# A change to a kernel

A Trainium2 kernel in Tile for eight cores. Each change is traced through the code before it is run; then its result is given, and at the end why.

## The inputs

From the reference program:

~~~python
kernel_name = 'mk_macaron_d1_jaxref_r8_0d8d45'
~~~

The reference program's inputs, by name, type and shape, before any split over the cores:

~~~text
L0_attn_x: bfloat16 [2, 1024, 128]
L0_attn_Wq: bfloat16 [128, 128]
L0_attn_Wk: bfloat16 [128, 128]
L0_attn_Wv: bfloat16 [128, 128]
L0_ffn_Wqkv: bfloat16 [6, 128, 3072]
L0_ffn_q_scale: bfloat16 [6, 64]
L0_ffn_k_scale: bfloat16 [6, 64]
L0_ffn_Wo: bfloat16 [6, 1024, 128]
L0_ffn_ln_g: bfloat16 [6, 128]
L0_ffn_ln_b: bfloat16 [6, 128]
L0_ffn_W1: bfloat16 [6, 128, 682]
L0_ffn_b1: bfloat16 [6, 682]
L0_ffn_W2: bfloat16 [6, 341, 128]
L0_ffn_b2: bfloat16 [6, 128]
~~~

## The kernel

This version passes the check below. Parts that the changes do not touch are left out, as marked.

~~~python
DEBUG=1
import contextlib
import heapq
import random
import numpy as np
from concourse import bass, mybir
from concourse.bass_isa import ReduceOp
from concourse.kernels.custom_comms.mesh import tile_mesh_allgather_device
BF = mybir.dt.bfloat16
F32 = mybir.dt.float32
I32 = mybir.dt.int32
ACT = mybir.ActivationFunctionType
ALU = mybir.AluOpType
NOSYNC = mybir.DependencyInfo(mybir.DependencyClass.NoSync, mybir.DependencyReason.DATA)
NL = 6
C = 128
HX = 36
XW = HX + 2 * C
HK = 32
W1, W2 = C - 2, HK + C + 2
HB = HK + 4
NH = 16
DI = 341
NEG = -1e30
FLOOR = 1e-36
GROUPS = [list(range(8))]
A, B = 0, 1
def input_shard_spec():
    return {}
def _host_tables():
    half = np.arange(0, 64, 2, dtype=np.float64)
    inv_freq = 1.0 / 10000.0 ** (half / 64)
    base = (half + 0.4 * 64) / (1.4 * 64)
    t = np.arange(HK + 2 * C, dtype=np.float64)
    ang = inv_freq[:, None] * t[None, :]
    zeta = base[:, None] ** ((t[None, :] - 144.0) / 16.0)
    c, s = np.cos(ang), np.sin(ang)
    tabs = [c * zeta, s * zeta, c / zeta, s / zeta]
    return np.concatenate([np.tile(a, (4, 1))[:, None, :] for a in tabs], axis=1)
def _host_masks():
    j = np.arange(C)[:, None]
    a = np.arange(C)[None, :]
    own = np.where((a - j >= 0) & (a - j <= 32), 0.0, NEG)
    a32 = np.arange(32)[None, :]
    blk = np.where(a32 <= np.arange(32)[:, None], 0.0, NEG)
    ma = np.full((4, C, 4, 160), NEG)
    ma[:, :, :, :C] = own[None, :, None, :]
    for first in range(1, 4):
        for g in range(4):
            ma[first, 32 * g : 32 * g + 32, g, C:] = blk
    mb = np.concatenate([own, np.full((C, 32), NEG)], axis=1)
    mb[96:128, C:] = blk
    return np.stack([mb, mb], axis=1), ma
class Plan:
# ... lines 55 to 59 left out
    def add(self, eng, dur, fn, deps=(), acq=(), rel=()):
        alt = eng if isinstance(eng, dict) else {eng: dur}
        self.ops.append((alt, isinstance(eng, dict), fn, [d for d in deps if d is not None], acq, rel))
        return len(self.ops) - 1
    def tails(self):
        n = len(self.ops)
        tail = [0.0] * n
        for i in range(n - 1, -1, -1):
            alt, _, _, deps, _, _ = self.ops[i]
            tail[i] += min(alt.values())
            for d in deps:
                tail[d] = max(tail[d], tail[i] + self.HOP)
        return tail
    def improve(self, iters):
        n = len(self.ops)
        tails = self.tails()
        kind, first, l = [], 0, -1
        for i in range(n):
            if l + 1 < len(self.starts) and i == self.starts[l + 1]:
                first, l = i, l + 1
            kind.append((l >= 0, i - first))
        names = sorted(set(kind))
        off = dict.fromkeys(names, 0.0)
        rnd = random.Random(1)
        def order():
            return [off[k] - t for k, t in zip(kind, tails)]
        best = self.simulate(order())[0]
        for _ in range(iters):
            ks = [rnd.choice(names) for _ in range(rnd.choice((1, 1, 2, 4)))]
            old = {k: off[k] for k in ks}
            for k in ks:
                off[k] += rnd.gauss(0, 2)
            r = self.simulate(order())
            if r is not None and r[0] <= best:
                best = r[0]
            else:
                off.update(old)
        if DEBUG: print("SPAN", best, n)
        return order()
# ... lines 99 to 200 left out
def kernel(tc, ins, outs):
# ... lines 202 to 205 left out
    def inline(name, arr, dt=F32):
        return nc.inline_tensor(np.ascontiguousarray(arr.astype(mybir.dt.np(dt))), name=name)
    n2_np = np.zeros((128, 4, 128))
    rb_np = np.zeros((128, 4, 128))
# ... lines 210 to 213 left out
    sel_np = np.zeros((128, 3, HX + C - 1))
# ... lines 215 to 217 left out
    cparts = [np.concatenate([np.eye(128), np.full((128, 128), 1.0 / 128)], axis=1), np.eye(128) - 1.0 / 128, n2_np.reshape(128, 512), rb_np.reshape(128, 512), sel_np.reshape(128, 3 * (HX + C - 1))]
    cpack_np = np.concatenate(cparts, axis=1)
    offs = np.cumsum([0] + [p.shape[1] for p in cparts])
# ... lines 221 to 225 left out
    flag_d = inline("flag_tab", np.repeat(np.array([0.0, 1.0, 1.0, 1.0])[:, None, None], 128, axis=1))
# ... lines 227 to 230 left out
    ts = nc.vector.tensor_scalar
    with contextlib.ExitStack() as st:
        const = st.enter_context(tc.tile_pool(name="const", bufs=1))
        wpool = st.enter_context(tc.tile_pool(name="weights", bufs=1))
        stg = st.enter_context(tc.tile_pool(name="stage", bufs=1))
        res = st.enter_context(tc.tile_pool(name="res", bufs=2))
        wk = st.enter_context(tc.tile_pool(name="work", bufs=1))
        wk2 = st.enter_context(tc.tile_pool(name="work2", bufs=2))
        wkg = st.enter_context(tc.tile_pool(name="workg", bufs=4))
        wkr = st.enter_context(tc.tile_pool(name="workr", bufs=8))
        wkq = st.enter_context(tc.tile_pool(name="workq", bufs=4))
        ps_a = st.enter_context(tc.tile_pool(name="ps_a", bufs=4, space=PS))
        ps_s = st.enter_context(tc.tile_pool(name="ps_s", bufs=1, space=PS))
        sbank = [ps_s.tile([128, 2, 512], F32, name=f"sb{i}") for i in range(2)]
        def psum(shape, name, dt=F32, tag="a"):
            return ps_a.tile(shape, dt, name=name, tag=tag)
        nc.scalar.preload_act_table_set("natural_log_exp_and_others")
# ... lines 248 to 257 stand in the diff
        nc.sync.dma_start(out=x_tok[0:HX, 2, :], in_=x_flat[bass.ds(halo_start, HX), :])
        cpack = const.tile([128, cpack_np.shape[1]], BF, name="cpack_b")
        nc.scalar.dma_start(out=cpack[:, 0 : offs[2]], in_=cpack_d[:, 0 : offs[2]])
        ident = cpack[:, 0:128]
        onesm = cpack[:, 128:256]
        cmat = cpack[:, offs[1] : offs[2]]
        n2sel = cpack[:, offs[2] : offs[3]].rearrange("p (g c) -> p g c", g=4)
        rbsel = cpack[:, offs[3] : offs[4]].rearrange("p (g c) -> p g c", g=4)
        sel3 = cpack[:, offs[4] : offs[5]].rearrange("p (j c) -> p j c", j=3)
        flag = const.tile([128, 1], F32, name="flag")
        nc.gpsimd.dma_start(out=flag[:], in_=flag_d[bass.ds(pid % 4, 1), :, :].rearrange("o p s -> (o p) s"))
        wqk, wv, wo, w1, w2, raw = [], [], [], [], [], [None] * NL
        for l in range(NL):
            wqk.append(wpool.tile([128, 2, 4, 2, 128], BF, name=f"wqk{l}"))
            wv.append(wpool.tile([128, 1024], BF, name=f"wv{l}"))
            wo.append(wpool.tile([128, 8, 128], BF, name=f"wo{l}"))
            w1.append(wpool.tile([128, 2, 384], BF, name=f"w1_{l}"))
            w2.append(wpool.tile([128, 3, 128], BF, name=f"w2_{l}"))
        def load_weights(l, then=lambda: None, rest=lambda: None):
            raw[l] = stg.tile([128, 2048], BF, name="wqk_raw")
            for c in (1024, 0):
                nc.sync.dma_start(out=raw[l][:, c : c + 1024], in_=ins["L0_ffn_Wqkv"][l, :, c : c + 1024])
            then()
            nc.sync.dma_start(out=wv[l][:], in_=ins["L0_ffn_Wqkv"][l, :, 2048:3072])
# ... lines 282 to 288 left out
        def prep_wqk(e, l, i, g):
            c = i * 1024 + g * 256
            (nc.vector if e == "DVE" else nc.gpsimd).tensor_copy(
                wqk[l][:, i, g, :, :].rearrange("p s (h d) -> p s h d", h=4),
                raw[l][:, c : c + 256].rearrange("p (h s d) -> p s h d", h=4, s=2),
            )
        prow = const.tile([18, 128], BF, name="prow")
        qrow = const.tile([24, 128], BF, name="qrow")
        for i, nm in enumerate(["L0_ffn_q_scale", "L0_ffn_k_scale"]):
            for hf in range(2):
                r = (i * 2 + hf) * 6
                nc.scalar.dma_start(out=qrow[r : r + 6, 0:32], in_=ins[nm][:, hf * 32 : hf * 32 + 32])
        tabs_f = wk.tile([128, 4, HK + 2 * C], F32, name="tabs_f", tag="big")
        maskb = const.tile([128, 2, 160], BF, name="maskb")
# ... lines 303 to 306 left out
        def load_rest():
            nc.sync.dma_start(out=maskb[:], in_=maskb_d[:, :, :])
            for i, nm in enumerate(["L0_ffn_b2", "L0_ffn_ln_g", "L0_ffn_ln_b"]):
                nc.sync.dma_start(out=prow[6 * i : 6 * i + 6, :], in_=ins[nm][:, :])
            nc.sync.dma_start(out=cpack[:, offs[4] :], in_=cpack_d[:, offs[4] :])
        load_weights(0, load_tables, load_rest)
        wat0 = const.tile([128, 3, 128], BF, name="wat")
        for i, nm in enumerate(["L0_attn_Wq", "L0_attn_Wk", "L0_attn_Wv"]):
            nc.sync.dma_start(out=wat0[:, i, :], in_=ins[nm][:, :])
        maska = const.tile([128, 4, 160], BF, name="maska")
        nc.gpsimd.dma_start(out=maska[:], in_=maska_d[bass.ds(pid % 4, 1), :, :, :].rearrange("o p s q -> (o p) s q"))
        b1l = const.tile([128, NL, 2, 128], BF, name="b1l")
# ... lines 319 to 322 left out
        vt = [[const.tile([128, NH, 65], BF, name=f"vt{c}{k}") for k in range(2)] for c in range(2)]
        vhs = [const.tile([128, 4, 65], BF, name=f"vh{k}") for k in range(2)]
        kfb = const.tile([128, 2, 7, HK], BF, name="kfb")
        nc.vector.memset(kfb[:], 0.0)
        xzb = const.tile([128, 640], BF, name="xz")
        nc.vector.memset(xzb[:], 0.0)
        tiny = const.tile([128, 1], F32, name="tiny")
        nc.vector.memset(tiny[:], 1e-36)
        epst = const.tile([128, 1], F32, name="epst")
# ... lines 332 to 337 left out
        lnk = const.tile([128, 1], F32, name="lnk")
        nc.vector.memset(lnk[:], float(10.0 * np.log(2.0)))
        blnsel = const.tile([128, NL, 130], BF, name="blnsel")
        nc.vector.memset(blnsel[:], 0.0)
        rs_all = const.tile([128, 2 * NL * 2, NH], F32, name="rs_all")
# ... lines 343 to 353 left out
        xt = const.tile([128, HX + 2 * C], BF, name="xt")
        for j, (o, n) in enumerate([(HX, 128), (HX + 128, 128), (0, HX)]):
            tp = psum([128, 128], "tp", BF)
            nc.tensor.transpose(tp[:, 0:n], x_tok[0:n, j, :], ident[0:n, 0:n])
            nc.vector.tensor_copy(xt[:, o : o + n], tp[:, 0:n])
        def norm_b(src):
            x = res.tile([128, XW], F32, name="x2")
            xc, y = layer_norm(src, C)
            if raw[0] is not None:
                for g in range(4):
                    for i in (1, 0):
                        prep_wqk("DVE", 0, i, g)
                raw[0] = None
            tt(x[:, HX + C :], xc[:], y[:, 0:C], op=ALU.mult)
            return x
        def plan_norm_a(add, x, src, stage):
            T = {}
            c0 = 0 if stage == 0 else HX
            n = HX + C - c0
# ... lines 373 to 375 left out
            def xsq():
                T["sq"] = wk.tile([128, HX + C], BF, name="lnsqa")
# ... lines 378 to 381 left out
            def lnv():
                T["y"] = wk.tile([128, HX + C], F32, name="rstda")
# ... lines 384 to 386 left out
            def scale():
                tt(x[:, c0 : HX + C], T["xc"][:], T["y"][:, 0:n], op=ALU.mult)
                if stage == 0:
                    ts(x[:, 0:HX], x[:, 0:HX], flag[:, 0:1], None, op0=ALU.mult)
            def exchange():
                T["ev"] = halo_send(x[:, XW - HX :])
            def receive():
                ts(x[:, 0:HX], T["ev"][:, bass.ds((vpid + 7) % 8, 1), :].rearrange("p o f -> p (o f)"), flag[:, 0:1], None, op0=ALU.mult)
            h = None
            if stage == 1:
                h = add("CC", 1.9, exchange)
                h = add("DVE", 0.1, receive, [h])
# ... lines 399 to 403 left out
            return [add("DVE", 0.35, scale, [a], rel=("a",)), h]
        x_first = norm_b(xt[:, HX + C :])
        pcol = const.tile([128, 128], F32, name="pcol")
        nqs = const.tile([128, 24], F32, name="nqs")
        bq = const.tile([128, 2, NL], F32, name="bq")
        aqs = const.tile([128, 24], F32, name="aqs")
        bqb = const.tile([128, NL], BF, name="bqb")
        mrow = const.tile([NL, 1], F32, name="mrow")
        mdiag = const.tile([128, NL], BF, name="mdiag")
        def plan_params(add, st8):
# ... lines 414 to 420 left out
            def scales():
                nc.vector.tensor_copy(pcol[:, 64:88], t["q"][:, 0:24])
                ts(nqs[:], pcol[:, 64:88], -1.0, None, op0=ALU.mult)
            a = add("DVE", 0.25, repeat)
            a = add("PE", 0.1, turn_scales, [a], acq=("a",))
            sc = st8["scales"] = add("DVE", 0.2, scales, [a], rel=("a",))
# ... lines 427 to 429 left out
            def columns():
                nc.vector.tensor_copy(pcol[:, 0:18], t["p"][:, 0:18])
                for l in range(NL):
                    nc.vector.tensor_copy(blnsel[:, l, 34:35], pcol[:, 12 + l : 13 + l])
            def pairs():
# ... lines 435 to 437 left out
                tt(bqb[:], bq[:, 0, :], bq[:, 1, :], op=ALU.mult)
            def rows():
                t["m"] = psum([128, 128], "pt", BF)
                nc.tensor.transpose(t["m"][0:NL, :], bqb[:], ident)
            def largest():
                nc.vector.tensor_reduce(mrow[:], t["m"][0:NL, :], axis=mybir.AxisListType.X, op=ALU.max)
                nc.vector.memset(mdiag[:], 0.0)
                ts(mdiag[0:NL, :], ident[0:NL, 0:NL], mrow[:, 0:1], None, op0=ALU.mult)
            def spread():
                t["b"] = psum([128, NL], "pmb")
                mm(t["b"][:], lhsT=ones[:], rhs=mdiag[:], start=True, stop=True)
            def bound():
                nc.vector.tensor_reduce(shift[:, 0:1], t["b"][:], axis=mybir.AxisListType.X, op=ALU.max)
                ts(shift[:, 1:2], shift[:, 0:1], 300.0 / 8, None, op0=ALU.is_gt)
                ts(shift[:, 2:3], shift[:, 0:1], -1.03, 70.0 / 8, op0=ALU.mult, op1=ALU.add)
                tt(shift[:, 3:4], shift[:, 2:3], shift[:, 1:2], op=ALU.mult)
                ts(maska[:], maska[:], shift[:, 3:4], None, op0=ALU.add)
                ts(maskb[:], maskb[:], shift[:, 3:4], None, op0=ALU.add)
                nc.vector.memset(maskb[0:1, :, C:160], float(np.log(FLOOR) / 8))
            a = add("PE", 0.1, turn, [st8["dma_mask"]], acq=("a",))
            c = add("DVE", 0.7, columns, [a], rel=("a",))
            a = add("DVE", 0.2, pairs, [sc])
            a = add("PE", 0.1, rows, [a], acq=("a",))
            a = add("DVE", 0.4, largest, [a], rel=("a",))
            a = add("PE", 0.1, spread, [a], acq=("a",))
# ... lines 463 to 476 stand in the diff
            for j in range(3):
                mm(pb[l, part][:], lhsT=blnsel[:, l, 2 - j : 130 - j], rhs=w1[l][:, part, j * 128 : j * 128 + 128], start=(j == 0), stop=(j == 2))
        def prep_bias_add(l, part):
            nc.vector.tensor_copy(b1l[32:64, l, part, :], pb[l, part][32:64, :])
        tabs, tabb = [None] * NL, [None] * NL
        def new_tab(l):
            tabs[l] = const.tile([128, 2, 2, 2, HK + 2 * C], BF, name=f"tab{l}")
            tabb[l] = const.tile([128, 2, 2, HB], BF, name=f"tabb{l}")
        def prep_tab(e, l, i, k):
            r = (2 * i + (1 if k in (1, 3) else 0)) * 6 + l
            sc = nqs[:, r : r + 1] if k == 3 else pcol[:, 64 + r : 65 + r]
            dst, src = tabs[l][:, k // 2, i, k % 2, :], tabs_f[:, 2 * i + k // 2, :]
            if e == "ACT":
                nc.scalar.activation(dst, src, ACT.Copy, scale=sc)
            else:
                ts(dst, src, sc, None, op0=ALU.mult)
        def prep_tabb(l):
            nc.gpsimd.tensor_copy(tabb[l][:, :, :, 0 : HK + 2], tabs[l][:, :, 1, :, C:W2])
            nc.gpsimd.tensor_copy(tabb[l][:, :, :, HK + 2 :], tabs[l][:, :, 0, :, W2 - 2 : W2])
        def filler(tag):
            t = psum([128, 512], "fill", tag=tag)
            mm(t[:], lhsT=ident, rhs=cpack[:, 0:512], start=True, stop=True)
        BUFS = {"a": 4, "s0": 1, "s1": 1, "qk": 4, "sq": 2, "rot": 2, "rota": 8, "qf": 4, "rps": 4, "on": 4, "aTs": 4}
        def copy(e, dst, src):
            {"ACT": nc.scalar.copy, "DVE": nc.vector.tensor_copy, "POOL": nc.gpsimd.tensor_copy}[e](dst, src)
        def either(n):
            return {"ACT": 0.05 + n / 1200, "DVE": 0.09 + n / 960}
        ok = const.tile([128, 1], F32, name="ok")
        ok_all = const.tile([128, 8, 1], F32, name="ok_all")
        okc = const.tile([128, 1], BF, name="okc")
        cnti = const.tile([1, 1], I32, name="cnti")
        def first_pass(stage, safe):
            return stage == 0 and not safe
        def build(stage, x, src, safe):
            pl = Plan(BUFS)
# ... lines 512 to 528 stand in the diff
            for l in range(NL):
                pl.starts.append(len(pl.ops))
                plan_layer(pl, add, st8, stage, l, safe)
            if stage == 1 and not safe:
# ... lines 533 to 539 stand in the diff
                    with tc.collective(replica_groups=GROUPS, shared_outs=[ok_all[:]], sems=1) as cc:
                        inc = cc.remote_dma_broadcast_einops(ok_all[:], ok[:], remote_sem=cc.sems[0], repeat="R p f -> S p R f")
                        cc.wait_inc(cc.sems[0], inc, acquire=[ok_all[:]])
                def count():
                    nc.vector.tensor_reduce(okc[:], ok_all[:].rearrange("p r o -> p (r o)"), axis=mybir.AxisListType.X, op=ALU.min)
                def total():
                    st8["cnt"] = psum([1, 1], "cnt")
                    mm(st8["cnt"][:], lhsT=okc[:], rhs=ones[:, 0:1], start=True, stop=True)
                def whole():
                    nc.vector.tensor_copy(cnti[:], st8["cnt"][:])
                a = add("DVE", 1.4, in_range, st8["norms"])
                a = add("CC", 3.0, tell, [a])
# ... lines 552 to 558 stand in the diff
        def plan_layer(pl, add, st8, stage, l, safe):
            par = l % 2
            T = {}
            def begin():
                T["x"], T["xs"] = st8["x"], st8["xs"]
                T["x1"] = res.tile([128, XW], F32, name="x1")
# ... lines 565 to 575 stand in the diff
                return T["xs"][:, HK + c * C : HK + c * C + C]
            def plan_project(c):
                w = W1 if c == B else C
                wh = HB if c == B else HK
                t0 = W2 if c == B else HK
                o_dep = st8["xs", c] + [b0]
                h_dep = st8["xs", A] + [b0]
                last_n2 = st8.get(("done", l - 1)) if c == B else None
                adds = []
                for g in range(4):
                    def proj(g=g):
                        pt = T["pt", c, g] = psum([128, 2, 2, w], "proj", tag="a")
                        for i in range(2):
                            for s in range(2):
                                mm(pt[:, i, s, :], lhsT=wqk[l][:, i, g, s, :], rhs=T["xs"][:, t0 : t0 + w], start=True, stop=True)
                    def evac(e, g=g):
                        T["qk", c, g] = wkg.tile([128, 2, 2, w], BF, name="qk")
                        copy(e, T["qk", c, g][:], T["pt", c, g][:])
                    def sq(e, g=g):
                        q = T["sq", c, g] = wk2.tile([128, 2, 2, w], BF, name="sq")
                        if e == "ACT":
                            nc.scalar.activation(q[:], T["qk", c, g][:], ACT.Square)
                        else:
                            tt(q[:], T["qk", c, g][:], T["qk", c, g][:], op=ALU.mult)
                    def n2(g=g):
                        if g == 0:
                            T["n2", c] = psum([128, 2 * w + wh], "n2")
                        for s in range(2):
                            mm(T["n2", c][:, 0 : 2 * w], lhsT=n2sel[:, g, :], rhs=T["sq", c, g][:, :, s, :], start=(g == 0 and s == 0), stop=(g == 3 and s == 1))
                    def rot(g=g):
                        p = T["rot", c, g] = wk2.tile([128, 2, 4, w], BF, name="rot")
                        tt(
                            p[:],
                            T["qk", c, g][:].rearrange("p i s t -> p (i s) t").unsqueeze(1).broadcast_to([128, 2, 4, w]),
                            tabs[l][:, :, :, :, t0 : t0 + w].rearrange("p j i s t -> p j (i s) t"),
                            op=ALU.mult,
# ... lines 612 to 620 left out
                    d = add({"ACT": 0.48, "DVE": 0.335}, None, sq, [b], acq=("sq",))
                    last_n2 = add("PE", 0.27, n2, [d, last_n2] + ([st8["dma_n2"]] if first_pass(stage, safe) else []), acq=("a",) if g == 0 else (), rel=("sq",))
                    e = add("DVE", 0.6, rot, [b, d] + wdep.get("t", []), acq=("rot",), rel=("qk",))
                    adds.append(add("POOL", 1.1, addp, [e], acq=("rota",), rel=("rot",)))
                def projh():
                    ph = T["ph", c] = psum([128, 4, 2, wh], "projh", tag="a")
                    for g in range(4):
                        for s in range(2):
                            if c == A:
                                mm(ph[:, g, s, :], lhsT=wqk[l][:, 1, g, s, :], rhs=T["xs"][:, 0:HK], start=True, stop=True)
                            else:
                                mm(ph[:, g, s, 0 : HK + 2], lhsT=wqk[l][:, 1, g, s, :], rhs=T["xs"][:, C:W2], start=True, stop=True)
                                mm(ph[:, g, s, HK + 2 :], lhsT=wqk[l][:, 0, g, s, :], rhs=T["xs"][:, W2 - 2 : W2], start=True, stop=True)
                def khev(e):
                    T["kh", c] = wk.tile([128, 4, 2, wh], BF, name=f"kh{c}")
                    copy(e, T["kh", c][:], T["ph", c][:])
                def sqh():
                    T["sqh", c] = wk.tile([128, 4, 2, wh], BF, name=f"sqh{c}")
                    tt(T["sqh", c][:], T["kh", c][:], T["kh", c][:], op=ALU.mult)
                def n2h():
                    for g in range(4):
                        for s in range(2):
                            mm(T["n2", c][:, 2 * w :], lhsT=n2sel[:, g, :], rhs=T["sqh", c][:, g, s, :], start=(g == 0 and s == 0), stop=(g == 3 and s == 1))
                def roth():
                    q = T["roth", c] = wk.tile([128, 2, 4, 2, wh], BF, name=f"roth{c}")
                    for j in range(2):
                        tab = tabs[l][:, j, 1, :, 0:HK] if c == A else tabb[l][:, j, :, :]
                        tt(q[:, j, :, :, :], T["kh", c][:], tab.unsqueeze(1).broadcast_to([128, 4, 2, wh]), op=ALU.mult)
# ... lines 649 to 653 left out
                d = add("DVE", 0.2, sqh, [b])
                n2h_op = add("PE", 0.14, n2h, [d, last_n2])
                def ln():
                    T["lnt", c] = wk.tile([128, 2 * w + wh], F32, name=f"lnt{c}")
                    nc.scalar.activation(T["lnt", c][:], T["n2", c][:], ACT.Ln, scale=float(2.0**20), bias=tiny[:, 0:1])
# ... lines 659 to 661 left out
                def clamp():
                    ts(T["rb", c][:], T["rb", c][:], 1e12, None, op0=ALU.min)
                f = add("ACT", 0.385, ln, [n2h_op, st8["eload"]], rel=("a",))
                f = add("ACT", 0.43, ex, [f])
                f = add("DVE", 0.145, clamp, [f])
                e = add("DVE", 0.41, roth, [b] + wdep.get("tb" if c == B else "t", []))
# ... lines 668 to 672 left out
                def kfh():
                    if c == A:
                        T["kfh", c] = wk2.tile([128, 2, 4, HK], BF, name="kfh")
                    tt(T["kfh", c][:] if c == A else kfb[:, :, 3:7, :], T["pah", c][:, :, :, 0:HK].rearrange("p g s t -> p s g t"), T["rph", c][:, :, 0:HK].unsqueeze(1).broadcast_to([128, 2, 4, HK]), op=ALU.mult)
                    if c == B:
                        for i in range(2):
                            k = HK + 2 - 2 * i
                            tt(T["qf", c][:, :, i, :, 0:2], T["pah", c][:, :, :, k : k + 2], T["rph", c][:, :, k : k + 2].unsqueeze(2).broadcast_to([128, 4, 2, 2]), op=ALU.mult)
                r = add("PE", 0.07, rph, [f], acq=("a",))
                hop_ = r
                for g in range(4):
# ... lines 684 to 686 left out
                    def rps(e, g=g):
                        T["rps", c, g] = wkg.tile([128, 2, w], BF, name="rps")
                        copy(e, T["rps", c, g][:], T["rp", c, g][:])
                    def mul(g=g):
                        if c == B:
# ... lines 692 to 697 left out
                        tt(q, T["pa", c, g][:], T["rps", c, g][:].unsqueeze(2).broadcast_to([128, 2, 2, w]), op=ALU.mult)
                    r = add("PE", 0.13, rp, [f], acq=("a",))
                    r = add(either(256), None, rps, [r], acq=("rps",), rel=("a",))
                    mult[c, g] = add("DVE", 0.335, mul, [r, adds[g]], acq=("qf",) if c == A else (), rel=("rota", "rps"))
                kfh_op[c] = add("DVE", 0.335 if c == A else 0.55, kfh, [hop_, ah] + ([mult[c, 0]] if c == B else []), rel=("a",))
            def plan_v(c, deps):
                vd = []
                for hf in range(2):
                    def vmm(hf=hf):
                        T["pv", c, hf] = psum([128, 8, 64], "vps", tag="a")
                        mm(T["pv", c, hf][:], lhsT=own(c), rhs=wv[l][:, hf * 512 : hf * 512 + 512], start=True, stop=True)
                    def vev(e, hf=hf):
                        copy(e, vt[c][par][:, hf * 8 : hf * 8 + 8, 0:64], T["pv", c, hf][:])
# ... lines 711 to 713 left out
            def xz():
                nc.gpsimd.tensor_copy(xzb[:].rearrange("p (g c) -> p g c", c=160)[:, :, 0:HK], T["xs"][:, 0:HK].unsqueeze(1).broadcast_to([128, 4, HK]))
            def vhmm():
                T["pvh"] = psum([128, 4, 64], "vhps", tag="a")
                for g in range(4):
                    mm(T["pvh"][:], lhsT=xzb[:, g * C : g * C + C], rhs=wv[l][:, g * 256 : g * 256 + 256], start=(g == 0), stop=(g == 3))
            def vhev(e):
                copy(e, vhs[par][:, :, 0:64], T["pvh"][:])
            plan_project(B)
            plan_project(A)
            a_dep = st8["xs", A] + [b0]
            a_dep = a_dep + ([st8["dma_wv"]] if first_pass(stage, safe) else [])
            plan_v(A, a_dep)
            plan_v(B, a_dep + st8["xs", B])
# ... lines 728 to 730 left out
            vready[B] = vready[B] + vready[A]
            vready[A] = vready[A] + [vhd]
            idx = (stage * NL + l) * 2
            exps, dones, fdeps = [], {}, {}
            def plan_scores(c, gp, hp):
                def scores():
# ... lines 737 to 739 left out
                    qk = [T["qf", B][:, g] if c == B else T["qf", A, g] for g in groups]
                    for i in range(2):
                        mm(sb[:, i, 0:320], lhsT=ident, rhs=maska[:, 2 * gp : 2 * gp + 2, :] if c == A else maskb[:], start=True, stop=False)
                    for s in range(2):
                        for k, g in enumerate(groups):
                            for i, r, pos in heads:
                                kf = T["kfh", A][r, s, :, :] if c == A else kfb[r, s, g : g + 4, :]
# ... lines 747 to 751 left out
                def ex_true_max():
                    for i in range(2):
# ... lines 754 to 759 left out
                        nc.scalar.activation(pbuf[c][:, 2 * hp + i, 2 * gp : 2 * gp + 2, 0:160], t[:, 0, :, :], ACT.Exp, scale=8.0)
                def ex():
                    if safe:
                        return ex_true_max()
                    nc.scalar.activation(
                        pbuf[c][:, 2 * hp : 2 * hp + 2, 2 * gp : 2 * gp + 2, 0:160],
# ... lines 766 to 769 left out
                a = add("PE", 0.95, scores, [mult[c, 2 * gp], mult[c, 2 * gp + 1], kfh_op[c], st8.get("sp")], acq=(f"s{hp}",), rel=("qf", "qf") if c == A and hp == 1 else ())
# ... lines 771 to 773 left out
            def plan_values(c, g, e):
                def values():
                    o = T["o", c, g] = psum([128, 4, 65], "o")
                    if c == A:
                        mm(o[:], lhsT=tinyl[:], rhs=tinyr[:], start=True, stop=False)
                    for h in range(4):
                        mm(o[:, h, :], lhsT=pbuf[c][:, h, g, 0:C], rhs=vt[c][par][:, 4 * g + h, :], start=c == B, stop=False)
                        mm(o[:, h, :], lhsT=pbuf[c][:, h, g, C:256], rhs=vhs[par][:, h, :] if c == A else vt[A][par][:, 4 * g + h, :], start=False, stop=c == B or h == 3)
                def norm():
                    o = T["o", c, g]
                    rs = rs_all[:, idx + c, 4 * g : 4 * g + 4]
                    nc.vector.reciprocal(rs.unsqueeze(2), o[:, :, 64:65])
                    T["on", c, g] = wkg.tile([128, 4, 64], BF, name="on")
                    tt(T["on", c, g][:], o[:, :, 0:64], rs.unsqueeze(2).broadcast_to([128, 4, 64]), op=ALU.mult)
# ... lines 788 to 790 left out
                        nc.tensor.transpose(tp[:, q, :], T["on", c, g][:, 2 * q : 2 * q + 2, :].rearrange("p a d -> p (a d)"), ident)
                def tev(e):
                    T["aT", c, g] = wkg.tile([128, 2, C], BF, name="aTs")
                    copy(e, T["aT", c, g][:], T["tp", c, g][:])
# ... lines 795 to 801 left out
                b = add("DVE", 0.56, norm, [a], acq=("on",), rel=("a",))
# ... lines 803 to 805 left out
                st8["mix", c] = add("PE", 0.14, mix, [b, st8.get(("mix", c)) if g else dones.get(B)], acq=("a",) if g == 0 else (), rel=("aTs",))
            def plan_done(c):
                o = HX + c * C
                def lo():
                    tt(T["xf"][0:64, o - 2 : o - 2 + C], T["x"][0:64, o : o + C], T["yo", c][0:64, :], op=ALU.add)
                def hi():
                    n = C if c == A else C - 1
                    tt(T["xf"][64:128, o - 1 : o - 1 + n], T["x"][64:128, o : o + n], T["yo", c][64:128, 0:n], op=ALU.add)
                def done():
                    tt(T["x1"][:, o : o + C], T["x"][:, o : o + C], T["yo", c][:], op=ALU.add)
                d = [st8["mix", c]]
                fdeps[c] = [add("DVE", 0.21, lo, d), add("DVE", 0.21, hi, d)]
                dones[c] = add("DVE", 0.21, done, d + fdeps[c], rel=("a",))
            es = {(c, gp): [plan_scores(c, gp, hp) for hp in range(2)] for c in (B, A) for gp in range(2)}
            for c in (B, A):
# ... lines 821 to 823 left out
                if c == B:
                    def exchange():
                        T["ev"] = halo_send(T["x1"][:, XW - HX :])
                    def receive():
                        ev = T["ev"][:, bass.ds((vpid + 7) % 8, 1), :].rearrange("p o f -> p (o f)")
                        ts(T["x1"][:, 0:HX], ev, flag[:, 0:1], None, op0=ALU.mult)
                        for r, k in ((slice(0, 64), 2), (slice(64, 128), 1)):
                            nc.gpsimd.tensor_copy(T["xf"][r, 0 : HX - k], T["x1"][r, k if k == 2 else 1 : HX])
                    hx = add("CC", 1.9, exchange, [dones[B]])
                    hrec = add("DVE", 0.45, receive, [hx])
            st8["done"] = dones[B]
            up, dn, every_row = slice(0, 64), slice(64, 128), slice(0, 128)
            e_dep = st8["eload"]
            split = HX + C - 1
            for c, c0, c1, deps in ((B, split, XW - 2, fdeps[B]), (A, 0, split, fdeps[A] + fdeps[B] + [hrec])):
                n = c1 - c0
                def xcm(c=c, c0=c0, n=n):
                    T["xc", c] = psum([128, n], "xc")
                    mm(T["xc", c][:], lhsT=cmat, rhs=T["xf"][:, c0 : c0 + n], start=True, stop=True)
# ... lines 843 to 853 left out
                def scale(c=c, c0=c0, n=n):
                    nc.vector.scalar_tensor_tensor(T["xn"][:, c0 : c0 + n], T["xc", c][:], pcol[:, 6 + l : 7 + l], T["rstd", c][:], op0=ALU.mult, op1=ALU.mult)
# ... lines 856 to 858 left out
                def w1m(part, c=c, c0=c0, c1=c1):
                    for j in range(3):
                        mm(T["w1", c, part][:, j, :], lhsT=w1[l][:, part, j * 128 : j * 128 + 128], rhs=T["xn"][:, c0:c1], start=False, stop=(j == 2))
# ... lines 862 to 864 left out
                def ht(c=c, n=n):
                    T["ht", c] = wk.tile([128, 3, n], BF, name=f"ht{c}")
                    tt(T["ht", c][:], T["w1", c, 0][:], T["gl", c][:], op=ALU.mult)
# ... lines 868 to 871 left out
                def out_cols(dst, r, k, t0, t1, c=c, c0=c0):
                    y0 = t0 + HX - 2 - c0
                    nc.vector.scalar_tensor_tensor(dst[r, t0 + k : t1 + k], T["y2", c][r, y0 : y0 + t1 - t0], pcol[r, l : l + 1], T["x1"][r, t0 + HX : t1 + HX], op0=ALU.add, op1=ALU.add)
                def x_lo(c=c, f=out_cols):
                    f(T["xs2"], up, HK, *((-HK, C + 1) if c == A else (C + 1, 2 * C)))
                def x_hi(c=c, f=out_cols):
                    f(T["xs2"], dn, HK + 1, *((-HK - 1, C + 1) if c == A else (C + 1, 2 * C - 1)))
                    if c == A:
                        ts(T["xs2"][dn, HK : HK + 1], T["xs2"][dn, HK : HK + 1], flag[dn, 0:1], None, op0=ALU.mult)
                def x_full(c=c, f=out_cols):
                    f(T["x2"], every_row, HX, *((0, C + 1) if c == A else (C + 1, 2 * C)))
                a = add("PE", 0.1, xcm, deps, acq=("a",))
                a = add("ACT", 0.19, xsq, [a])
                a = add("PE", 0.1, var, [a], acq=("a",))
                a = add("ACT", 0.28, lnv, [a, e_dep], rel=("a",))
                ev_ = add("ACT", 0.23, exv, [a])
                sc_ = add("DVE", 0.3, scale, [ev_], rel=("a",))
                gl_op = add("ACT", 1.28, lambda: nc.scalar.preload_act_table_set("gelu_and_others"), (exps if c == B else []) + [ev_])
                wb = [ev_, st8.get(("b", l))]
                g0 = add("PE", 0.05 + 3 * n / 1950, lambda f=w1b: f(1), wb, acq=("a",))
                g_ = add("PE", 0.05 + 3 * n / 1950, lambda f=w1m: f(1), [sc_, g0])
                g_ = add("ACT", 0.08 + n * 3 / 1200, gelu, [g_, gl_op], rel=("a",))
                e_dep = add("ACT", 1.28, lambda: nc.scalar.preload_act_table_set("natural_log_exp_and_others"), [g_])
                p0 = add("PE", 0.05 + 3 * n / 1950, lambda f=w1b: f(0), wb + [g0], acq=("a",))
# ... lines 896 to 902 stand in the diff
            if first_pass(stage, safe) and l + 1 < NL:
                plan_prep(add, st8, l + 1, [dones[B]])
        def plan_prep(add, st8, l, deps, tab=None):
            w = {}
            for g in range(4):
                w[g] = [] if l == 0 else [add({"DVE": 0.14, "POOL": 0.35}, None, lambda e, i=i, g=g: prep_wqk(e, l, i, g), deps) for i in (1, 0)]
            tb0 = add("SP", 0.0, lambda: new_tab(l), deps + [st8["scales"]])
            w["t"] = [add({"DVE": 0.28, "ACT": 0.4}, None, lambda e, i=i, k=k: prep_tab(e, l, i, k), [tb0, tab]) for i in (1, 0) for k in range(4)]
            w["tb"] = [add("POOL", 0.35, lambda: prep_tabb(l), w["t"])]
            b_ = []
            for part in range(2):
                a = add("PE", 0.2, lambda part=part: prep_bias_mm(l, part), deps + [st8["sp"]], acq=("a",))
                b_.append(add("DVE", 0.2, lambda part=part: prep_bias_add(l, part), [a], rel=("a",)))
            w["all"] = sum((w[g] for g in range(4)), [])
            st8["w", l] = w
            st8["b", l] = add("SP", 0.0, lambda: None, b_)
        def halo_send(src):
            ev = wk.tile([128, 8, HX], F32, name="halo_all")
            with tc.collective(replica_groups=GROUPS, shared_outs=[ev[:]], sems=1) as cc:
                inc = cc.remote_dma_broadcast_einops(ev[:], src, remote_sem=cc.sems[0], repeat="R p f -> S p R f")
                cc.wait_inc(cc.sems[0], inc, acquire=[ev[:]])
            return ev
        def once(shape, dt, name):
            if name not in made:
                made[name] = const.tile(shape, dt, name=name)
            return made[name]
        def forward(safe):
# ... lines 930 to 936 stand in the diff
                mm(pw[:], lhsT=wat0[:, 0, :], rhs=wat0[:, 1, :], start=True, stop=True)
                nc.vector.tensor_copy(wqkm[:], pw[:])
# ... lines 939 to 946 stand in the diff
            every = wk.tile([128, 8, 2 * C], BF, name="every", tag="big")
            tile_mesh_allgather_device(tc, every[:], mine[:], "R p f -> S p R f", replica_groups=GROUPS)
            gb = [pbuf[c][:].rearrange("p h g q -> p (h g q)").rearrange("p (n q) -> p n q", n=4) for c in range(2)]
            kfl = gb[0][:, 0, :]
            nc.vector.tensor_copy(kfl.rearrange("p (r f) -> p r f", r=4), every[:, bass.ds(vpid & 4, 4), :])
            qT = once([128, 2 * C], BF, "qT")
            pq = psum([128, 2 * C], "pq")
            mm(pq[:], lhsT=wqkm[:], rhs=mine[:], start=True, stop=True)
            nc.vector.tensor_copy(qT[:], pq[:])
            vg = gb[0][:, 1, :].rearrange("p (a b) -> p a b", a=8)
            for t in (1, 0):
                for hf in range(2):
                    mm(sbank[t][:, hf, :], lhsT=qT[:, t * 128 : (t + 1) * 128], rhs=kfl[:, hf * 512 : (hf + 1) * 512], start=True, stop=True)
            mx = [once([128, 4], F32, f"mx{t}") for t in range(2)]
            sm = [once([128, 4], F32, f"sm{t}") for t in range(2)]
            for t in (1, 0):
                for hf in range(2):
                    nc.vector.tensor_reduce(mx[t][:, 2 + hf : 3 + hf], sbank[t][:, hf, :], axis=mybir.AxisListType.X, op=ALU.max)
                tt(mx[t][:, 0:1], mx[t][:, 2:3], mx[t][:, 3:4], op=ALU.max)
                ts(mx[t][:, 1:2], mx[t][:, 0:1], -1.0, None, op0=ALU.mult)
# ... lines 967 to 971 left out
            for hf in range(2):
# ... lines 973 to 975 left out
                nc.scalar.copy(vg[:, hf * 4 : hf * 4 + 4, :].rearrange("p a b -> p (a b)"), pv[:])
            for t in (1, 0):
                nc.vector.reciprocal(sm[t][:, 1:2], sm[t][:, 0:1])
                tp = psum([128, 8, 128], "tpg", BF)
                for j in range(8):
                    nc.tensor.transpose(tp[:, j, :], pg[t][:, j * 128 : (j + 1) * 128], ident)
                nc.vector.tensor_copy(ptb[t][:, 0:4, :], tp[:, 0:4, :])
                nc.scalar.copy(ptb[t][:, 4:8, :], tp[:, 4:8, :])
                og = psum([128, C], "og")
                for j in range(8):
                    mm(og[:], lhsT=ptb[t][:, j, :], rhs=vg[:, j, :], start=(j == 0), stop=(j == 7))
                on = once([128, C], BF, f"on{t}")
                ts(on[:], og[:], sm[t][:, 1:2], float(1.0 / np.sqrt(128.0)), op0=ALU.mult, op1=ALU.mult)
                nc.tensor.transpose(att[:, t, :], on[:], ident)
            x2f = once([128, 2 * C], F32, "x2f")
            x2fb = once([128, 2 * C], BF, "x2fb")
            for t in (1, 0):
                tt(x2f[:, t * C : t * C + C], x1f[:, t * C : t * C + C], att[:, t, :], op=ALU.add)
                nc.vector.tensor_copy(x2fb[:, t * C : t * C + C], x2f[:, t * C : t * C + C])
            for c in range(2):
# ... lines 996 to 1002 stand in the diff
            fot = once([128, 2, 128], BF, "fot")
            nc.vector.tensor_copy(fot[:], fo[:])
            every3 = wk.tile([128, 8, 256], BF, name="every3", tag="big")
            tile_mesh_allgather_device(tc, every3[:], fot[:].rearrange("p a d -> p (a d)"), "R p f -> S p R f", replica_groups=GROUPS)
            ofl = out[:, :, :].rearrange("b n d -> (b n) d").rearrange("(r p) d -> p r d", p=128)
            e3 = every3[:].rearrange("p r (a d) -> p (r a) d", a=2)
            for i, eng in enumerate((nc.sync, nc.scalar)):
                eng.dma_start(out=ofl[:, 8 * i : 8 * i + 8], in_=e3[:, 8 * i : 8 * i + 8])
        forward(False)
        good = nc.values_load(cnti[:], min_val=0, max_val=128)
        with tc.If(good < 128):
            nc.vector.memset(maskb[0:1, :, C:160], NEG)
            forward(True)
~~~

## The check

Each version is built for the chip and then run in the instruction-level simulator with its race detector on. The run must end, and the outputs must be finite and agree with the reference within bounds. A version can fail by a data race, a semaphore race, a deadlock, NaN or inf, wrong values, a read of memory that it has not written, or a refusal by the build. The simulator fills memory that was never written with NaN and refuses most reads of bytes that still belong to an earlier tile. Tile gives a tile its slot at its first write; tiles of one tag take their slots in the order in which the code first writes them, while other ready work may be reordered; a deadlock over slots is found when the kernel is built.

## Change 1, to the kernel above

~~~diff
--- before.py
+++ after.py
@@ -248,10 +248,17 @@
         pbuf = [const.tile([128, 4, 4, 256], BF, name=f"pb{c}") for c in range(2)]
         made = {}
         def empty_columns(c):
-            (nc.gpsimd if c == A or made else nc.vector).memset(pbuf[c][:, :, :, 160:256], 0.0)
-            (nc.gpsimd if c == A or made else nc.vector).memset(pbuf[c][0:1, :, :, 160:256], FLOOR)
+            (nc.gpsimd if c == A or made else nc.vector).memset(pbuf[c][:, :, :, 160:256], FLOOR)
         for c in range(2):
             empty_columns(c)
+        ones = const.tile([128, 128], BF, name="ones")
+        nc.vector.memset(ones[:], 1.0)
+        tinyl = const.tile([128, 128], BF, name="tinyl")
+        nc.vector.memset(tinyl[:], 0.0)
+        nc.vector.memset(tinyl[0:1, :], float(np.sqrt(FLOOR)))
+        tinyr = const.tile([128, 4, 65], BF, name="tinyr")
+        nc.vector.memset(tinyr[:], 0.0)
+        nc.vector.memset(tinyr[0:1, :, 64:65], float(np.sqrt(FLOOR)))
         x_tok = const.tile([128, 3, 128], BF, name="x_tok")
         halo_start = ((pid + 7) % 8) * 256 + (256 - HX)
         nc.sync.dma_start(out=x_tok[:, 0:2, :], in_=x_flat[bass.ds(pid * 256, 256), :].rearrange("(a p) d -> p a d", p=128))
@@ -463,14 +470,6 @@
             a = add("DVE", 1.0, bound, [a] + [st8["dma_mask"]], rel=("a",))
             return add("SP", 0.0, lambda: None, [a, c])
         shift = const.tile([128, 4], F32, name="shift")
-        ones = const.tile([128, 128], BF, name="ones")
-        nc.vector.memset(ones[:], 1.0)
-        tinyl = const.tile([128, 128], BF, name="tinyl")
-        nc.vector.memset(tinyl[:], 0.0)
-        nc.vector.memset(tinyl[0:1, :], float(np.sqrt(FLOOR)))
-        tinyr = const.tile([128, 4, 65], BF, name="tinyr")
-        nc.vector.memset(tinyr[:], 0.0)
-        nc.vector.memset(tinyr[0:1, :, 64:65], float(np.sqrt(FLOOR)))
         pb = {}
         def prep_bias_mm(l, part):
             pb[l, part] = psum([128, 128], "pb", tag="a")
@@ -512,17 +511,17 @@
             add = pl.add
             st8 = {"x": x, "eload": None, "done": None}
             def first():
-                st8["xs"] = wk2.tile([128, HK + 2 * C], BF, name="xs")
-            f = add("SP", 0.0, first)
+                st8["xs"] = st8["xs0"] = wk2.tile([128, HK + 2 * C], BF, name="xs")
+            f = st8["f"] = add("SP", 0.0, first)
             if first_pass(stage, safe):
-                for nm, t in (("raw", 0.3), ("n2", 1.5), ("tab", 3.0), ("wv", 4.0), ("mask", 5.5)):
+                for nm, t in (("raw", 0.1), ("n2", 0.5), ("tab", 2.0), ("wv", 3.0), ("mask", 3.5)):
                     st8["dma_" + nm] = add("DMA" + nm, t, lambda: None)
                 st8["sp"] = plan_params(add, st8)
                 plan_prep(add, st8, 0, [st8["dma_raw"]], st8["dma_tab"])
             def lo(e, c0, n):
-                copy(e, st8["xs"][0:64, c0 : c0 + n], x[0:64, c0 + HX - HK : c0 + HX - HK + n])
+                copy(e, st8["xs0"][0:64, c0 : c0 + n], x[0:64, c0 + HX - HK : c0 + HX - HK + n])
             def hi(e, c0, n):
-                copy(e, st8["xs"][64:128, c0 : c0 + n], x[64:128, c0 + HX - HK - 1 : c0 + HX - HK - 1 + n])
+                copy(e, st8["xs0"][64:128, c0 : c0 + n], x[64:128, c0 + HX - HK - 1 : c0 + HX - HK - 1 + n])
             na = plan_norm_a(add, x, src, stage)
             for c, c0, n in ((B, W2, W1), (A, 0, W2)):
                 st8["xs", c] = [add({"DVE": 0.15}, None, lambda e, c0=c0, n=n, h=h: h(e, c0, n), [f] + (na if c == A else [])) for h in (lo, hi)]
@@ -533,7 +532,7 @@
                 def in_range():
                     t = wk.tile([128, 2, 2 * NL * 2 * NH], F32, name="in_range", tag="big")
                     rs = rs_all[:].rearrange("p a b -> p (a b)")
-                    ts(t[:, 0, :], rs, 1e30, None, op0=ALU.is_lt)
+                    ts(t[:, 0, :], rs, 1e27, None, op0=ALU.is_lt)
                     nc.vector.scalar_tensor_tensor(t[:, 1, :], rs, 1e-30, t[:, 0, :], op0=ALU.is_gt, op1=ALU.mult)
                     nc.vector.tensor_reduce(ok[:], t[:, 1, :], axis=mybir.AxisListType.X, op=ALU.min)
                 def tell():
@@ -552,7 +551,7 @@
                 a = add("DVE", 0.1, count, [a])
                 a = add("PE", 0.1, total, [a], acq=("a",))
                 add("DVE", 0.1, whole, [a], rel=("a",))
-            best = [-t for t in pl.tails()] if safe else pl.improve(300)
+            best = [-t for t in pl.tails()] if safe else pl.improve(600)
             with tc.manual_schedule(engines={mybir.EngineType.PE, mybir.EngineType.Activation, mybir.EngineType.DVE, mybir.EngineType.Pool}):
                 pl.run(best, filler)
             return st8["x"]
@@ -565,11 +564,12 @@
                 T["x2"] = res.tile([128, XW], F32, name="x2")
                 T["xn"] = wk.tile([128, XW - 2], BF, name="xn")
                 T["xf"] = wk.tile([128, XW - 2], BF, name="xf")
-                st8["x"], st8["xs"] = T["x2"], wk2.tile([128, HK + 2 * C], BF, name="xs")
-                T["xs2"] = st8["xs"]
+                st8["x"] = T["x2"]
+                if l + 1 < NL:
+                    st8["xs"] = T["xs2"] = wk2.tile([128, HK + 2 * C], BF, name="xs")
                 if first_pass(stage, safe) and l + 1 < NL:
                     load_weights(l + 1)
-            b0 = add("SP", 0.0, begin, [st8["done"]] + st8["xs", A] + st8["xs", B] if l == 0 else [st8["done"]])
+            b0 = add("SP", 0.0, begin, [st8["f"]] if l == 0 else [st8["done"]])
             wdep = st8.get(("w", l), {})
             mult, kfh_op, vready = {}, {}, {}
             def own(c):
@@ -896,7 +896,7 @@
                 p_ = add("PE", 0.05 + 3 * n / 1950, lambda f=w1m: f(0), [sc_, p0])
                 h_ = add("DVE", 0.08 + n * 3 / 960, ht, [g_, p_], rel=("a",))
                 y_ = add("PE", n * 3 / 1950, y2, [h_], acq=("a",))
-                st8["xs", c] = [add("DVE", 0.08 + n / 960, x_lo, [y_]), add("DVE", 0.08 + n / 960 + (0.1 if c == A else 0), x_hi, [y_])]
+                st8["xs", c] = [] if l == NL - 1 else [add("DVE", 0.08 + n / 960, x_lo, [y_]), add("DVE", 0.08 + n / 960 + (0.1 if c == A else 0), x_hi, [y_])]
                 add("DVE", 0.08 + n / 960, x_full, [y_] + st8["xs", c], rel=("a",))
             st8["eload"] = e_dep
             st8["done", l] = dones[A]
@@ -930,7 +930,10 @@
             x = norm_b(xt[:, HX + C :]) if safe else x_first
             x = build(0, x, xt, safe)
             x1f = once([128, 2 * C], F32, "x1f")
-            nc.vector.scalar_tensor_tensor(x1f[:], x[:, HX:], 0.5, xt[:, HX:], op0=ALU.mult, op1=ALU.add)
+            xb1 = once([128, 2 * C], BF, "xb1")
+            for dst in (xb1, x1f):
+                for t0, t1 in ((C + 1, 2 * C), (0, C + 1)):
+                    nc.vector.scalar_tensor_tensor(dst[:, t0:t1], x[:, HX + t0 : HX + t1], 0.5, xt[:, HX + t0 : HX + t1], op0=ALU.mult, op1=ALU.add)
             wqkm, wvt = once([128, 128], BF, "wqkm"), once([128, 128], BF, "wvt")
             if not safe:
                 pw = psum([128, 128], "pw")
@@ -939,8 +942,6 @@
                 pw = psum([128, 128], "pw", BF)
                 nc.tensor.transpose(pw[:], wat0[:, 2, :], ident)
                 nc.vector.tensor_copy(wvt[:], pw[:])
-            xb1 = once([128, 2 * C], BF, "xb1")
-            nc.vector.tensor_copy(xb1[:], x1f[:])
             mine = once([128, 2 * C], BF, "mine")
             xc, y = layer_norm(xb1[:], 2 * C)
             tt(mine[:], xc[:], y[:, 0 : 2 * C], op=ALU.mult)
@@ -996,7 +997,8 @@
                 empty_columns(c)
             x = build(1, norm_b(x2fb[:, C:]), x2fb, safe)
             fin = once([128, 2 * C], BF, "fin")
-            nc.vector.scalar_tensor_tensor(fin[:], x[:, HX:], 0.5, x2f[:], op0=ALU.mult, op1=ALU.add)
+            for t0, t1 in ((C + 1, 2 * C), (0, C + 1)):
+                nc.vector.scalar_tensor_tensor(fin[:, t0:t1], x[:, HX + t0 : HX + t1], 0.5, x2f[:, t0:t1], op0=ALU.mult, op1=ALU.add)
             fo = psum([128, 2, 128], "fo", BF)
             for t in range(2):
                 nc.tensor.transpose(fo[:, t, :], fin[:, t * 128 : (t + 1) * 128], ident)
~~~

### Trace

1. Hunks in order.
 - (a) `empty_columns`: one memset of `pbuf[c][:, :, :, 160:256]` to FLOOR on all 128 rows, instead of zero everywhere and FLOOR on row 0.
 - (b) `ones`, `tinyl`, `tinyr` are built earlier, with the same shapes and values, and removed from their old place.
 - (c) `build`: `first` stores the tile under `xs` and `xs0`; `lo`/`hi` write `xs0`; the modelled DMA times shrink; `f` is kept in `st8`.
 - (d) `in_range`: upper bound 1e30 becomes 1e27.
 - (e) `improve(300)` becomes 600.
 - (f) `begin`: no new `xs` tile in the last layer; `b0` of layer 0 depends only on `f`.
 - (g) The last layer drops `x_lo` and `x_hi`.
 - (h) `x1f` and `xb1` are each written directly, in two column ranges; the old copy goes.
 - (i) `fin` is written in two ranges.

2. Hunk (a), coverage. The kept memset spans every partition of columns 160:256, which contains the old row-0 write, so no byte of that range is left unwritten. Columns 0:160 are written by `ex` through `pbuf[c][:, 2*hp : 2*hp+2, 2*gp : 2*gp+2, 0:160]`; the four (gp, hp) pairs cover all h and g. The matmul reads `pbuf[c][:, h, g, 0:C]` and `C:256`, so all 256 columns have a writer. FLOOR = 1e-36 is above the smallest normal bf16 (about 1.2e-38), so it does not vanish. The memset is legal on VectorE and GpSimd in SBUF.

3. Hunk (a), values. Do the extra 127 rows spoil a sum? For c = A, columns 160:256 multiply `vhs`; for c = B, they multiply `vt[A]`. Each such query gains at most 128 × 1e-36 = 1.28e-34 in the denominator, and the same weight times v in the numerator. `norm` divides by column 64. `in_range` accepts only `rs` < 1e27, a denominator above 1e-27, so the relative addition is at most about 1.3e-7 times the size of v. That is far below bf16 rounding, and hunk (d) is what tightens this: at 1e30 it would have been about 1.3e-4. In the safe pass the exponent is taken against a true maximum by the name `ex_true_max`; its lines are partly left out, but a largest weight near 1 dwarfs 1e-34.

4. Hunk (a), the other factor. Are the `vhs` and `vt` rows finite? `vhs[par][:, :, 0:64]` is filled by `vhev` from a 128-row matmul over `xzb`, whose zeros and copied columns are all written. The writer of column 64 is in left-out lines; those rows were already operands, and even a zero weight times NaN would be NaN, so nothing newly read appears here.

5. Hunk (a), the reuse. Between the stages `gb` views `pbuf` and overwrites it with gathered data; then `for c in range(2): empty_columns(c)` restores 160:256 before `build(1, ...)`. `made` is not empty then, so GpSimd does it. Old readers are transposes and matmuls through `kfl`, `vg` and related views of the same tiles, so Tile orders the memset after them. With one memset in place of two, no GpSimd-to-GpSimd overlap remains within one `empty_columns` call.

6. Hunk (b). `ones[:]` is read by `spread` and `total`, `tinyl` and `tinyr` by `values`; all run inside `build`, after both old and new positions. FLOOR is a module constant. Each tile is still allocated once in `const`, so the space is unchanged. The only DVE neighbours are independent memsets. Nothing waits on the removed block except through the tiles.

7. Hunks (c) and (f), the names. Why `xs0`? With `b0` depending only on `f`, `begin` of layer 0 may run before `lo`. Run it: `first` sets xs = xs0 = tile P. `begin(0)` sets `T["xs"]` = P, then `st8["xs"]` = `T["xs2"]` = Q. `lo` and `hi` afterwards write `st8["xs0"]` = P. Projections read `T["xs"]` = P. Right. `begin(1)` waits on `st8["done"]` = dones[B] of layer 0, takes `T["xs"]` = Q and makes R. `begin(5)` takes the tile made by `begin(4)` and makes none.

8. Does every reader of P still wait for `lo`/`hi`? `b0` formerly carried `st8["xs", A] + st8["xs", B]`. Readers: `o_dep = st8["xs", c] + [b0]`, `h_dep = st8["xs", A] + [b0]`, `a_dep = st8["xs", A] + [b0]`, `plan_v(B, a_dep + st8["xs", B])`. For c = B the projection reads t0 = 162 with width W1 = 290 − 32... worked properly: W1 = C − 2 = 126, so columns 162 to 288, exactly the range B writes (W2 = 162, n = 126). For A, t0 = 32 and w = 128 gives 32 to 160, inside A's 0:162. `projh` for B reads `C:W2` = 128:162, A's part; the add line for it is left out, but `h_dep` is built from A's keys for it. `own(B)` reads 160:288, covered by both lists. `xz` and `vhmm` have left-out add lines; they read 0:32 and `xzb`. The moved dependency is therefore replaced wherever the printed lists are used, and real ordering comes from Tile once the code order is right.

9. `begin(0)` also calls `load_weights(1)` earlier. Does that overwrite live raw data? `raw` has bufs=1. Readers of raw[0] are `prep_wqk("DVE", 0, i, g)` in `norm_b`, run at `x_first`, before `build`. So the DMA into raw[1] waits for readers already issued on DVE, and no cycle forms. Sync-queue DMAs for the tables and `maskb` were issued before in `load_weights(0, load_tables, load_rest)`. Layer 1's `prep_wqk` depends on dones[B], later than `begin(0)`, so `raw[1]` is set when used.

10. Slots of `xs` (bufs=2): P, Q, R, ... alternate. R is first written by layer 1's `x_lo`, after layer 0's readers of P have fed layer 0's output and its `mix`. Per stage there are now 6 tiles instead of 7; the slot parity at the next stage's `first` moves, but Tile waits on release either way. `x1`, `x2`, `xn`, `xf` tiles are only named earlier at layer 0; a slot comes with the first write, whose order is set by the same data chain.

11. Hunk (g). In layer 5 `st8["xs", c]` = [], and `x_full` keeps `[y_]` and `rel=("a",)`; it is the sole reader of y2 left, so the release is right. `T["xs2"]` is absent, but only the unadded `x_lo`/`x_hi` use it in printed lines. The empty lists are not read after layer 5.

12. Hunks (c) and (e), scheduling. DMA durations and iteration count affect the modelled order. `improve` keeps an order only when `r is not None and r[0] <= best`, so a model-rejected order is dropped. Does the model miss a slot? `xs` is outside `BUFS`, but step 10 orders it by data. Whether another unmodelled tag meets a bad order under the new draw rests on the left-out `run`; the printed lines show none.

13. Hunks (h), (i). Ranges (129, 256) and (0, 129) cover 256 columns without overlap. `x[:, HX+129 : HX+256]` = 165:292, and 36:165: both are written by layer 5's `x_full` for B and A, which uses the same C + 1 split. `xb1` gets one rounding from fp32, as the old copy did. All operands are SBUF on VectorE starting at partition 0, so no quadrant differs. `x1f` is still fp32 for `x2f`.

14. Hunk (d), control. Should a row fall between 1e27 and 1e30, `cnti` drops below 128 and `forward(True)` recomputes; that is slower but valid. A bound on the other side is untouched.

15. Weighing: no fault is met. The riskiest access is `lo`/`hi` writing P after `begin(0)` has renamed `st8["xs"]`, closed by `st8["xs0"]` together with `o_dep = st8["xs", c] + [b0]`. The remaining doubt is a newly searched order over tiles outside the model. The version is expected to pass.

Verdict before the run: it passes the check (chance of passing: 88 in 100).

### Result

The version passed the check.

## Why change 1 passed

A near version read memory that it had not written, or went out of bounds:

~~~text
concourse.bass_interp.WorkerFailure: Worker process crashed during simulation: 1 (exit code 1), 2 (exit code 1), 3 (exit code 1), 4 (exit code 1), 5 (exit code 1), 6 (exit code 1), 7 (exit code 1), 8 (exit code 1)
Worker 1 raised RuntimeError: Attempt to read data for sbuf tensor xs_293 (id: 81) accessed memory that's uninitialized
(The other workers' errors are in this exception's `raised`, and on stderr.)
~~~

From that version to this one:

~~~diff
--- before.py
+++ after.py
@@ -512,5 +512,5 @@
             st8 = {"x": x, "eload": None, "done": None}
             def first():
-                st8["xs"] = wk2.tile([128, HK + 2 * C], BF, name="xs")
+                st8["xs"] = st8["xs0"] = wk2.tile([128, HK + 2 * C], BF, name="xs")
             f = st8["f"] = add("SP", 0.0, first)
             if first_pass(stage, safe):
@@ -520,7 +520,7 @@
                 plan_prep(add, st8, 0, [st8["dma_raw"]], st8["dma_tab"])
             def lo(e, c0, n):
-                copy(e, st8["xs"][0:64, c0 : c0 + n], x[0:64, c0 + HX - HK : c0 + HX - HK + n])
+                copy(e, st8["xs0"][0:64, c0 : c0 + n], x[0:64, c0 + HX - HK : c0 + HX - HK + n])
             def hi(e, c0, n):
-                copy(e, st8["xs"][64:128, c0 : c0 + n], x[64:128, c0 + HX - HK - 1 : c0 + HX - HK - 1 + n])
+                copy(e, st8["xs0"][64:128, c0 : c0 + n], x[64:128, c0 + HX - HK - 1 : c0 + HX - HK - 1 + n])
             na = plan_norm_a(add, x, src, stage)
             for c, c0, n in ((B, W2, W1), (A, 0, W2)):
@@ -552,5 +552,5 @@
                 a = add("PE", 0.1, total, [a], acq=("a",))
                 add("DVE", 0.1, whole, [a], rel=("a",))
-            best = [-t for t in pl.tails()] if safe else pl.improve(10)
+            best = [-t for t in pl.tails()] if safe else pl.improve(600)
             with tc.manual_schedule(engines={mybir.EngineType.PE, mybir.EngineType.Activation, mybir.EngineType.DVE, mybir.EngineType.Pool}):
                 pl.run(best, filler)
@@ -570,5 +570,5 @@
                 if first_pass(stage, safe) and l + 1 < NL:
                     load_weights(l + 1)
-            b0 = add("SP", 0.0, begin, [st8["f"]] + st8["xs", B] if l == 0 else [st8["done"]])
+            b0 = add("SP", 0.0, begin, [st8["f"]] if l == 0 else [st8["done"]])
             wdep = st8.get(("w", l), {})
             mult, kfh_op, vready = {}, {}, {}
~~~

The easiest break was the moved dependency of `b0`. `begin` rebinds `st8["xs"]` to the second tile, and in the kernel before the change layer 0's `b0` waited for both `st8["xs", A]` and `st8["xs", B]`, so `lo` and `hi` had finished with the name before it moved. Now `b0` waits only for `st8["f"]`, so `begin` may run first. The copies still reach the first tile because `first` also binds `st8["xs0"]`, and `lo` and `hi` write that name.

The near version shows what this prevents. Its `b0` waited for `f` and `st8["xs", B]` only. The A copies also need `na`, so `begin` could run before them, and they resolved `st8["xs"]` to the new tile. Columns 0:162 of the first tile, which `T["xs"]` names, then had no writer. The message, an uninitialized read of `xs_293`, fits; that this is the first tile, and which instruction read it, is likely, since the message names neither.

The deciding rule comes from the code and the message: a closure looks its name up when its op runs, and the simulator refuses most reads of unwritten bytes. Readers of the first tile still wait for its writers through `o_dep`, `h_dep` and `a_dep`, with `st8["xs", B]` added for `plan_v(B, ...)`. The memset rests on `1e27`: 128 × 1e-36 against 1e-27 is 1.28e-7.

On a chip. No chip run of this version is shown, and a pass in the simulator leaves that open.

The trace in hindsight. The forecast was right. Step 7 decided it by running the names: P bound by `first`, Q by `begin(0)`, copies sent to P through `xs0`. Step 8 then recounted the ranges: 126 columns from 162 to 288, and 0:162. Only a slip there is false, "W1 = 290 − 32", where W1 is 126, corrected in the same sentence. Step 3's 1.3e-7 and 1.3e-4 and step 10's six tiles in place of seven recount correctly. Steps 3, 4, 8 and 12 rested partly on left-out lines (`ex_true_max`, column 64, the add lines of the halo ops, `run`). The pass settles step 12's doubt for this searched order; the run need not have exercised the `forward(True)` path.

To carry over. When a dependency is dropped so that an op which rebinds a shared name may run earlier, check every deferred closure that looks the name up when it runs, and that each still reaches the tile its readers hold.
